# A change to a kernel

A Trainium2 kernel in raw Bass. Each change is traced through the code before it is run; then its result is given, and at the end why.

## The inputs

The reference program's inputs, by name, type and shape:

~~~text
x: float32 [6250, 256]
src: int32 [100000]
dst: int32 [100000]
L0_gnn_W: float32 [256, 256]
L0_gnn_att_src: float32 [8, 32]
L0_gnn_att_dst: float32 [8, 32]
L0_gnn_bias: float32 [256]
L0_mix_wq: float32 [256, 256]
L0_mix_bq: float32 [256]
L0_mix_wk: float32 [256, 256]
L0_mix_bk: float32 [256]
L0_mix_wv: float32 [256, 256]
L0_mix_bv: float32 [256]
L0_mix_wo: float32 [256, 256]
L0_mix_bo: float32 [256]
L0_ffn_Wr: float32 [256, 8]
L0_ffn_br: float32 [8]
L0_ffn_W1: float32 [8, 256, 512]
L0_ffn_b1: float32 [8, 512]
L0_ffn_W2: float32 [8, 512, 256]
L0_ffn_b2: float32 [8, 256]
L0_ffn_gamma: float32 [256]
L0_ffn_beta: float32 [256]
~~~

## The kernel

This version passes the check below. Parts that the changes do not touch are left out, as marked.

~~~python
from contextlib import ExitStack
import concourse.bass as bass
from concourse import mybir
F32 = mybir.dt.float32
I32 = mybir.dt.int32
BF16 = mybir.dt.bfloat16
ALU = mybir.AluOpType
ACT = mybir.ActivationFunctionType
AX_X = mybir.AxisListType.X
P = 128
N, D = 6250, 256
HEADS, FH = 8, 32
EDGES = 100000
# ... lines 14 to 22 left out
NT = -(-N // P)
# ... lines 24 to 27 left out
HW = D + 2 * HEADS
QUAD = 4
BODY = 4 * QUAD
ET = 784
EP = ET * P
STEPS = ET + NT - 1
BODIES = STEPS // BODY
SC = -(-STEPS // P)
SW = SC * P
WHOLE = EDGES // P
NB = NT - 1
CH = 112
CL = EP // CH
SUMS = (0, 1, 3, 4)
AD_AT = 448
# ... lines 43 to 48 stand in the diff
              gamma, beta, out, table, src_pad, dst_pad, asrc_tab, smax_tab, xn_d, xa_d, dst_rows, spread):
    with ExitStack() as ctx:
        def sb(name, shape, dt=F32):
            return ctx.enter_context(nc.sbuf_tensor(name, shape, dt))
        def sem(name):
            return ctx.enter_context(nc.semaphore(name))
        bank = [ctx.enter_context(nc.psum_tensor(f"bank{i}", [P, 512], F32)) for i in range(8)]
        xT = sb("xT", [P, C * NP])
        xTv = xT[:].rearrange("p (c n) -> p c n", c=C)
        acc = sb("acc", [P, NT * ROW])
        accx = acc[:, 0:NT * D].rearrange("p (n f) -> p n f", f=D)
        accv = acc[:].rearrange("p (n f) -> p n f", f=ROW)
        aa = sb("aa", [P, NT * 24])
        aav = aa[:].rearrange("p (n k) -> p n k", k=24)
        mr = sb("mr", [P, NT * 2])
        mrv = mr[:].rearrange("p (n k) -> p n k", k=2)
        ident = sb("ident", [P, P])
        iota_f = sb("iota_f", [P, P])
        ones = sb("ones", [P, P])
        zeros = sb("zeros", [P, D])
        headmask = sb("headmask", [P, P])
# ... lines 70 to 76 stand in the diff
        bet = sb("bet", [P, D])
        wrs = sb("wrs", [P, C, EXPERTS])
        brow_aa = sb("brow_aa", [1, SW], I32)
        brow_acc = sb("brow_acc", [1, SW], I32)
        dl = sb("dl", [P, SW])
        srci = sb("srci", [P, SW], I32)
        idx = sb("idx", [P, BODY], I32)
        kb = sb("kb", [P, C, HEADS])
        m_sb = sb("m_sb", [P, C, D])
# ... lines 86 to 92 stand in the diff
        def area(size, parts=P, ints=False):
            a = at[0]
            at[0] += size
# ... lines 96 to 102 stand in the diff
        pad_i = area(2 * (EP - EDGES), 1, True).rearrange("p (k e) -> p k e", k=2)
        rows_i = area(2 * SW, ints=True).rearrange("p (k c e) -> p k c e", k=2, c=SC)
        rows_f = area(2 * SW).rearrange("p (k c e) -> p k c e", k=2, c=SC)
        dlb = area(SW // 2).bitcast(BF16).rearrange("p (c e) -> p c e", c=SC)
        stats = area(48).rearrange("p (t k) -> p t k", k=6)
        mv = [area(16).rearrange("p (t k) -> p t k", k=2) for _ in range(2)]
        rstd = [area(8) for _ in range(2)]
        attb = area(2 * D).rearrange("p (k f) -> p k f", k=2)
        xs = [area(D) for _ in range(2)]
# ... lines 112 to 118 stand in the diff
        oh = [area(QUAD * P).rearrange("p (t d) -> p t d", t=QUAD) for _ in range(4)]
        oht = [area(QUAD * P).rearrange("p (t e) -> p t e", t=QUAD) for _ in range(2)]
        away = [area(QUAD * P).rearrange("p (t d) -> p t d", t=QUAD) for _ in range(2)]
        dlr = area(BODY * P // 2).bitcast(BF16).rearrange("p (t e) -> p t e", t=BODY)
        et, el = area(QUAD * HEADS).rearrange("p (t k) -> p t k", t=QUAD), area(QUAD * HEADS).rearrange("p (t k) -> p t k", t=QUAD)
        eu = [area(QUAD * HEADS).rearrange("p (t k) -> p t k", t=QUAD) for _ in range(2)]
        ev = area(QUAD * HEADS).rearrange("p (t k) -> p t k", t=QUAD)
        kxs = area(2 * D).rearrange("p (c n) -> p c n", c=C)
        ea, eb, ph, qn = area(2 * D), area(2 * D), area(2 * D), area(2 * D)
        xg = area(2 * D).rearrange("p (t f) -> p t f", f=D)
        xr, xo = area(2 * D).rearrange("p (t f) -> p t f", f=D), area(2 * D).rearrange("p (t f) -> p t f", f=D)
        rq, rq2, rqx = area(16), area(16), area(2 * D)
        kvg, ksum = area(C * D).rearrange("p (m f) -> p m f", m=C), area(C)
        gT, kvm, ksr = area(C * D), area(C * P).rearrange("p (m f) -> p m f", m=C), area(D, 1)
        at[0] = 0
        ys = [area(2 * D).rearrange("p (t f) -> p t f", f=D) for _ in range(2)]
        xa = [area(2 * D).rearrange("p (t f) -> p t f", f=D) for _ in range(2)]
        st2 = area(12).rearrange("p (t k) -> p t k", k=6)
        ab2 = [area(4).rearrange("p (t k) -> p t k", k=2) for _ in range(2)]
        mv2 = [area(4).rearrange("p (t k) -> p t k", k=2) for _ in range(2)]
# ... lines 139 to 146 left out
        zt, ot = ([area(D) for _ in range(2)] for _ in range(2))
        yb = [dl[:, D * k:D * k + D] for k in range(2)]
        st3, mv3 = area(6), area(2)
        const, ld, pads, padded, wts, w_att = (sem(n) for n in ("const", "ld", "pads", "padded", "weights", "w_att"))
        setup_dve, setup_pe, rows_got, watt = (sem(n) for n in ("setup_dve", "setup_pe", "rows_got", "watt"))
        x_in, x_rest = [sem(f"x_in{i}") for i in range(2)], sem("x_rest")
        rstd_made, rstd2_made, rstd3_made = (sem(n) for n in ("rstd_made", "rstd2_made", "rstd3_made"))
        stat, xs_made, xn_made, xs_turned, xts_out, xts_kept = (sem(n) for n in ("stat", "xs_made", "xn_made", "xs_turned", "xts_out", "xts_kept"))
        h_made, ht_out, aa_kept, gen_zero = (sem(n) for n in ("h_made", "ht_out", "aa_kept", "gen_zero"))
        xn_stored = [sem(f"xn_stored{i}") for i in range(2)]
        stored = [sem(f"table_stored{i}") for i in range(2)]
        rows_turned, srci_made, shift_dve, shift_pe, sm_ready, shift_ready = (sem(n) for n in ("rows_turned", "srci_made", "shift_dve", "shift_pe", "sm_ready", "shift_ready"))
# ... lines 159 to 165 stand in the diff
        added = [sem(f"added{t}") for t in range(QUAD)]
        et_made, el_made, away_made, dlr_used, ksum_added, dlb_made, dst_rows_out = (
            sem(n) for n in ("et_made", "el_made", "away_made", "dlr_used", "ksum_added", "dlb_made", "dst_rows_out"))
        dlr_in = [sem(f"dlr_in{j}") for j in range(4)]
        got = [sem(f"gathered{i}") for i in range(BODY)]
        xg_in, kx_out, k_made, k_out, phi_made, g_made = (sem(n) for n in ("xg_in", "kx_out", "k_made", "k_out", "phi_made", "g_made"))
        m_dve, m_pe = sem("m_dve"), sem("m_pe")
        xr_in, q_made, q_out, phiq_made, norm_made, norm_dve, rq_made, rqx_made, rq_spread, qn_made, att_made, xo_made, xo_stored, xo_free = (
            sem(n) for n in ("xr_in", "q_made", "q_out", "phiq_made", "norm_made", "norm_dve", "rq_made", "rqx_made",
                             "rq_spread", "qn_made", "att_made", "xo_made", "xo_stored", "xo_free"))
        den_done, x1_dve, x1_scaled, ab_made, x1_made, y_made, y_turned, y_out, y_used = (sem(n) for n in ("den_done", "x1_dve", "x1_scaled", "ab_made", "x1_made", "y_made", "y_turned", "y_out", "y_used"))
        xa_in = [sem(f"xa_in{i}") for i in range(2)]
        route_dve, route_pe, route_act, picked, w1_in, w2_in, w2_scaled = (
            sem(n) for n in ("route_dve", "route_pe", "route_act", "picked", "w1_in", "w2_in", "w2_scaled"))
        hid_made, hid_out, moe_made, yb_made, yb_full, z_made, z_dve, zn_made, zg_made, out_made = (
            sem(n) for n in ("hid_made", "hid_out", "moe_made", "yb_made", "yb_full", "z_made", "z_dve", "zn_made", "zg_made", "out_made"))
        out_stored = [sem(f"out_stored{i}") for i in range(2)]
# ... lines 183 to 195 left out
        def exact_maxima_pool(pool):
            dst_flat, src_flat = dst_pad.rearrange("t e -> (t e)"), src_pad.rearrange("t e -> (t e)")
            pool.wait_ge(zeroed, 7)
# ... lines 199 to 207 left out
            pool.sem_inc(gen_pool, 1)
# ... lines 209 to 219 left out
            pool.sem_inc(gen_pool, 1)
# ... lines 221 to 240 left out
        def exact_maxima_dve(dve, linker):
# ... lines 242 to 251 left out
            then(dve.tensor_copy(ends[:, 1, :], f_dst[:, CL - 1:CL].broadcast_to([CH, HEADS])))
            dve.tensor_copy(ends[:, 2, :], f_dst[:, 0:1].broadcast_to([CH, HEADS]))
# ... lines 254 to 277 left out
        settled = sem("settled")
        def settle(eng):
            eng.sem_inc(settled, 1)
        def blocks_of(engine, starts, width, k, n):
            return nc.values_load_multi_w_load_instructions(
                starts[0:1, bass.ds(k, n)], engines=[engine], min_val=0, max_val=NB * width,
                skip_runtime_bounds_check_because="a block is the sum of NB comparisons, times width")[1]
        def rows_of(t, i, n=1):
            return t[bass.ds(i * P, n * P), :].rearrange("(n p) f -> p n f", p=P)
        @block.sync
        def _(sp):
            with nc.allow_non_contiguous_dma(reason="the last destination of each edge tile"):
                sp.dma_start(ld_i, dst[0:WHOLE * P].rearrange("(t e) -> e t", e=P)[P - 1:P, :]).then_inc(ld, 16)
            for k in range(2):
                sp.dma_start(accx[:, 8 * k:8 * k + 8, :], rows_of(x, 8 * k, 8)).then_inc(x_in[k], 16)
            for k, (a, b) in enumerate(((src, src_pad), (dst, dst_pad))):
                flat = b.rearrange("t e -> (t e)")
                sp.dma_start(flat[0:EDGES].rearrange("(a b) -> a b", a=32), a.rearrange("(a b) -> a b", a=32)).then_inc(padded, 16)
                if k == 0:
                    sp.wait_ge(pads, 2)
# ... lines 298 to 305 stand in the diff
                sp.dma_start(t[:], w.rearrange("(a f) -> a f", a=1).broadcast_to([P, D])).then_inc(out_stored[k], 16)
            for k, w in enumerate((g_as, g_ad)):
                sp.dma_start(attb[:, k, :], w.rearrange("(a h) f -> a (h f)", a=1).broadcast_to([P, D])).then_inc(stored[k], 16)
            sp.dma_start(accx[:, 16:NT - 1, :], rows_of(x, 16, NT - 17)).then_inc(x_rest, 16)
            sp.wait_ge(const, CONSTS)
            sp.dma_start(accx[0:LAST, NT - 1, :], x[(NT - 1) * P:N, :]).then_inc(x_rest, 16)
            def store(u, h):
                g = 2 * u + h
                sp.wait_ge(ht_out, 8 * (g + 1) + 2)
                sp.dma_start(rows_of(table, 8 * g, 8), ht[:, 8 * h:8 * h + 8, 0:ROW]).then_inc(stored[h], 16)
                sp.wait_ge(xn_made, 8 * (g + 1))
                sp.wait_ge(xn_stored[h], 16 * u + 16)
                sp.dma_start(rows_of(xn_d, 8 * g, 8), accx[:, bass.ds(8 * g, 8), :]).then_inc(xn_stored[h], 16)
            for h in range(2):
                sp.sem_inc(xn_stored[h], 16)
# ... lines 321 to 324 left out
            sp.dma_start(table[(NT - 1) * P:NP, :], ht[:, 0, 0:ROW]).then_inc(stored[0], 16)
# ... lines 326 to 338 left out
            def att(r, w=2):
                sp.wait_ge(xo_made, r + 1)
                if w == 2:
                    sp.dma_start(xr, rows_of(x, 2 * r, 2)).then_inc(xr_in, 16)
                else:
                    sp.dma_start(xr[0:LAST, 0, :], x[(NT - 1) * P:N, :]).then_inc(xr_in, 16)
                sp.wait_ge(xo_made, r + 2)
                if w == 2:
                    sp.dma_start(rows_of(xa_d, 2 * r, 2), xo).then_inc(xo_stored, 16)
                else:
                    sp.dma_start(xa_d[(NT - 1) * P:NP, :], xo[:, 0, :]).then_inc(xo_stored, 16)
                sp.wait_ge(xo_stored, 16 * (r + 1))
                sp.sem_inc(xo_free, 1)
# ... lines 352 to 354 left out
            with sp.Fori(0, PAIRS) as r:
                att(r)
            att(PAIRS, 1)
# ... lines 358 to 369 left out
            for e in range(TOPK):
# ... lines 371 to 375 left out
                sp.dma_start(b2s[:, e, :], b2[pick, :].broadcast_to([P, D])).then_inc(w2_in, 16)
# ... lines 377 to 385 left out
        def _(pool):
            n = [0]
            def link(ins):
                n[0] += 1
                ins.then_inc(const, 1)
                pool.wait_ge(const, n[0])
            pool.memset(pad_i[:, 0, :], 0).then_inc(pads, 1)
            pool.memset(pad_i[:, 1, :], PAD_DST).then_inc(pads, 1)
            link(pool.memset(ones[:], 1.0))
            pool.memset(half[:], -0.5)
            link(pool.memset(zeros[:], 0.0))
            link(pool.memset(ident[:], 0.0))
            link(pool.affine_select(out=ident[:], in_=ident[:], compare_op=ALU.not_equal, fill=1.0, base=0,
                                    pattern=[[-1, P]], channel_multiplier=1))
            link(pool.iota(place[:], [[0, 1]], base=0, channel_multiplier=1, allow_small_or_imprecise_dtypes=True))
            link(pool.iota(bnum, [[0, 1]], base=1, channel_multiplier=1, allow_small_or_imprecise_dtypes=True))
            link(pool.iota(bthr, [[0, 1]], base=P, channel_multiplier=P, allow_small_or_imprecise_dtypes=True))
            link(pool.iota(stepk, [[1, SW]], base=0, channel_multiplier=0, allow_small_or_imprecise_dtypes=True))
            link(pool.iota(kcol, [[P, SC]], base=0, channel_multiplier=1, allow_small_or_imprecise_dtypes=True))
            link(pool.iota(iota_f[:], [[1, P]], base=0, channel_multiplier=0, allow_small_or_imprecise_dtypes=True))
            link(pool.memset(headmask[:], 0.0))
            for k in range(P // FH):
                last = pool.memset(headmask[FH * k:FH * k + FH, FH * k:FH * k + FH], 1.0)
            link(last)
            link(pool.memset(kbmask[:], 0.0))
# ... lines 411 to 413 left out
            link(last)
            link(pool.memset(accx[:, NT - 1, :], 0.0))
            assert n[0] == CONSTS, n[0]
            def deviation(g, h, width=8):
                pool.wait_ge(stat, 3 * g + 3)
                pool.tensor_tensor(rstd[h][:, 0:width], mv[h][:, 0:width, 1], half[:, 0:width], ALU.pow).then_inc(rstd_made, 1)
            for k, t in enumerate((dst_pad, src_pad)):
                deviation(k, k)
                if k == 0:
                    pool.wait_ge(setup_dve, 8)
                    pool.wait_ge(padded, 64)
                for c in range(SC):
# ... lines 426 to 432 stand in the diff
            def zero(u, h):
                pool.wait_ge(xn_stored[h], 16 * u + 32)
                g = 2 * u + h
                pool.memset(accx[:, 8 * g:8 * g + 8, :], 0.0).then_inc(zeroed, 1)
            pool.sem_inc(aa_kept, 16)
            with pool.Fori(0, 2) as u:
                for h in range(2):
                    for j in range(8):
                        keep(16 * u + 8 * h + j, 8 * h + j)
                    deviation(2 * u + 2 + h, h)
            for j in range(8):
                keep(32 + j, j)
# ... lines 445 to 455 left out
            pool.memset(acc[:, (NT - 1) * D:], 0.0).then_inc(zeroed, 1)
# ... lines 457 to 460 left out
            pool.sem_inc(sm_ready, 1)
# ... lines 462 to 471 left out
            with pool.Fori(0, BODIES) as i:
                gathers(i)
            pool.sem_inc(x1_made, 2)
# ... lines 475 to 507 left out
            pool.sem_inc(out_made, 2)
# ... lines 509 to 513 left out
        def _(act):
            act.sem_inc(xts_out, 2)
            act.sem_inc(xts_kept, 2)
            act.sem_inc(ht_out, 2)
# ... lines 518 to 523 left out
            def h_out(i, j, q, u, first):
# ... lines 525 to 528 left out
                act.copy(ht[:, j, :], bank[2 + q][:, 0:HW]).then_inc(ht_out, 1)
# ... lines 530 to 549 left out
            def load_dlr(q, j):
                act.wait_ge(dlr_used, q + 1)
                act.dma_start(dlr[:, QUAD * (j % 4):QUAD * (j % 4) + QUAD, :],
                              dst_rows[bass.ds(QUAD * q, QUAD), :].rearrange("(a t) e -> a t e", a=1).broadcast_to([P, QUAD, P])).then_inc(dlr_in[j % 4], 16)
# ... lines 554 to 558 left out
            def one_hots(q, j, u):
# ... lines 560 to 564 left out
                act.activation(oh[j % 4], away[1], ACT.Relu, bias=ones[:, 0:1], scale=-1.0).then_inc(oh_made, 1)
                act.wait_ge(dlr_used, q + 1 + 4)
                act.wait_ge(ad_made, q + 1)
                act.activation(oht[j % 2], away[0], ACT.Relu, bias=ones[:, 0:1], scale=-1.0).then_inc(oht_made, 1)
# ... lines 569 to 576 left out
            def kv_h0(r, w=2):
                n = w * P
                act.wait_ge(k_made, r + 1)
                act.copy(kxs[:, :, 0:n], xTv[:, :, bass.ds(2 * P * r, n)]).then_inc(kx_out, 1)
            def kv_h1(r, w=2):
                act.wait_ge(k_made, r + 2)
                act.wait_ge(phi_made, r + 1)
                act.activation(ea[:, 0:w * D], bank[5][:, 0:w * D], ACT.Exp)
                act.activation(eb[:, 0:w * D], bank[5][:, 0:w * D], ACT.Relu).then_inc(k_out, 1)
            def att_h0(r, w=2):
                n = w * P
                act.wait_ge(q_made, r + 1)
                act.wait_ge(phiq_made, r + 1)
                for m in range(C):
                    sl = slice(m * 2 * P, m * 2 * P + n)
                    act.activation(ea[:, sl], bank[5][:, sl], ACT.Exp, bias=bqs[:, m:m + 1])
                    last = act.activation(eb[:, sl], bank[5][:, sl], ACT.Relu, bias=bqs[:, m:m + 1])
                last.then_inc(q_out, 1)
            def att_h1(r, w=2):
                act.wait_ge(rq_made, r + 1)
                act.wait_ge(rq_spread, r + 1)
                act.copy(rqx[:, 0:w * D].rearrange("p (k f) -> p k f", f=FH),
                         rq[:, 0:w * HEADS].unsqueeze(2).broadcast_to([P, w * HEADS, FH])).then_inc(rqx_made, 1)
            def body(i, early, late, left=2):
                for j in range(4):
                    q = 4 * i + j
                    if j in early:
                        early[j]()
                    if left:
                        one_hot_far(q + 4)
                    if left or j < 2:
                        p_of(q + 2, j + 2)
                    if left:
                        stage(q + 2, j + 2)
                        one_hots(q + 4, j, i + 1)
                        if left > 1:
                            load_dlr(q + 8, j)
                    if j in late:
                        late[j]()
            act.sem_inc(dlr_used, 4)
            act.sem_inc(p_made, 2)
            act.sem_inc(oht_made, 1)
            act.sem_inc(oh_made, 1)
            act.sem_inc(k_out, 1)
            act.sem_inc(q_out, 1)
            act.wait_ge(dst_rows_out, 16)
            for q in range(4):
                load_dlr(q, q)
            for q in range(4):
                one_hot_far(q)
                one_hots(q, q, 0)
                load_dlr(q + 4, q)
                if q >= 2:
                    p_of(q - 2, q - 2)
# ... lines 631 to 643 stand in the diff
                act.copy(xTv[:, :, bass.ds(2 * P * r, w * P)],
                         bank[q][:].rearrange("p (c n) -> p c n", c=C)[:, :, 0:w * P]).then_inc(y_out, 1)
            def normalize(r, q, w=2):
                act.wait_ge(ab_made, 3 * r + 3 + 3)
                act.wait_ge(y_used, r + 1)
                for t in range(w):
                    x1 = accv[:, bass.ds(2 * r + t, 1), 0:D].rearrange("p a f -> p (a f)")
                    last = act.activation(ys[q][:, t, :], x1, ACT.Identity, bias=ab2[q][:, t, 1:2], scale=ab2[q][:, t, 0:1])
                last.then_inc(y_made, 1)
            act.sem_inc(y_out, 2)
            act.sem_inc(y_made, 2)
            normalize(0, 0)
# ... lines 656 to 672 left out
            act.sem_inc(hid_out, 4)
# ... lines 674 to 677 left out
        def _(pe):
            pe.wait_ge(const, CONSTS)
            pe.wait_ge(setup_dve, 1)
            cut = (0, 400, WHOLE)
            for k in range(2):
                last = pe.matmul(bank[k][0:NB, 0:cut[k + 1] - cut[k]], ones[0:1, 0:NB], ld_f[0:1, cut[k]:cut[k + 1]], start=True, stop=True)
            last.then_inc(setup_pe, 1)
            pe.wait_ge(setup_dve, 5)
            for k in range(2):
                pe.matmul(bank[2 + k][0:1, 0:SW // 2], ones[0:NB, 0:1], moved[:, k * SW // 2:(k + 1) * SW // 2], start=True, stop=True)
            for c in range(SC):
                last = pe.matmul(bank[4][:, c:c + 1], moved[:, c * P:c * P + P], ones[0:NB, 0:1], start=True, stop=True)
            last.then_inc(setup_pe, 1)
            pe.sem_inc(xs_turned, 2)
            pe.sem_inc(h_made, 4)
# ... lines 693 to 700 left out
            def project(i, q, k):
                pe.wait_ge(xts_out, i + 1 + 2)
                pe.wait_ge(ht_out, i + 1)
                for c in range(C):
                    last = pe.matmul(bank[2 + q][:, 0:HW], xts[k][:, c, :], wg[:, c, :], start=(c == 0), stop=(c == C - 1))
# ... lines 706 to 723 left out
            for k in (1, 0):
                for c in range(SC):
                    b = 2 * k + c // 4
                    last = pe.transpose(bank[b][:, c % 4 * P:c % 4 * P + P], rows_f[:, k, c, :], ident[:])
                last.then_inc(rows_turned, 1)
            pe.wait_ge(shift_dve, 2)
            pe.transpose(bank[4][0:16, 0:P], ext, ident[:]).then_inc(shift_pe, 1)
            pe.wait_ge(shift_dve, 4)
            pe.matmul(bank[4][:, 128:144], ones[0:16, :], exd, start=True, stop=True).then_inc(shift_pe, 1)
            pe.wait_ge(shift_dve, 8)
            general = pe.value_load(flag[0:1, 0:1], min_val=0, max_val=1)
            with pe.If(general):
                exact_maxima_pe(pe)
# ... lines 737 to 742 stand in the diff
            def spread_ad(q, j, b):
                pe.wait_ge(oht_made, q + 1 + 1)
                if not (isinstance(q, int) and q < 2):
                    pe.wait_ge(eu_made, q - 1)
                for t in range(QUAD):
                    o = AD_AT + 16 * t
                    last = pe.matmul(bank[2 if j % 2 == 0 else 7][:, o:o + 16], oht[j % 2][:, t, :], aa[:, 8:][:, bass.ds(b[t], 16)], start=True, stop=True)
                last.then_inc(ad_made, 1)
            def sum_up(q, j):
                pe.wait_ge(oh_made, q + 1 + 1)
                pe.wait_ge(weighed, q + 1)
                for t in range(QUAD):
                    pe.wait_ge(added[t], q + 4 if t < QUAD - 1 else q + 5)
                    last = pe.matmul(bank[SUMS[t]][:, 0:ROW], oh[j % 4][:, t, :], gath[:, 4 * (j % 4) + t, :], start=True, stop=True)
                last.then_inc(summed, 1)
            def kv_h0(r, ts, w=2):
                pe.wait_ge(kx_out, r + 1)
                pe.wait_ge(k_out, r + 1)
# ... lines 761 to 767 stand in the diff
                    last.then_inc(k_made, 1)
            def kv_h2(r, w=2):
                k = P if w == 2 else LAST
                pe.wait_ge(phi_made, r + 2)
                pe.wait_ge(xg_in, 16 * r + 16)
                for m in range(C):
                    for t in range(w):
                        pe.matmul(bank[6][:, m * D:m * D + D], ph[0:k, t * D + m * P:t * D + m * P + P], xg[0:k, t, :],
                                  start=False, stop=(w == 1 and m == C - 1))
                for m in range(C):
                    for t in range(w):
                        last = pe.matmul(bank[5][:, m:m + 1], ph[0:k, t * D + m * P:t * D + m * P + P], ones[0:k, 0:1],
                                         start=(t == 0), stop=(t == w - 1))
                last.then_inc(g_made, 1)
            def m_stage():
# ... lines 783 to 790 left out
                for m in range(C):
                    o = bank[5][:, m * P:m * P + P]
                    pe.matmul(o, bvs[0:1, m * P:m * P + P], ksr[0:1, m * P:m * P + P], start=True, stop=False)
# ... lines 794 to 801 left out
            def att_h0(r, w=2):
                n = w * P
                pe.wait_ge(q_out, r + 1)
                if not (isinstance(r, int) and r == 0):
                    pe.wait_ge(xo_made, r)
                for m in range(C):
                    for c in range(C):
                        last = pe.matmul(bank[5][:, m * 2 * P:m * 2 * P + n], wqs[:, c, m * P:m * P + P], xTv[:, c, bass.ds(2 * P * r, n)],
                                         start=(c == 0), stop=(c == C - 1))
                last.then_inc(q_made, 1)
            def att_h1(r, w=2):
                pe.wait_ge(phiq_made, r + 2)
                for t in range(w):
                    for m in range(C):
                        last = pe.matmul(bank[5][:, 8 * t:8 * t + 8], ph[:, m * 2 * P + t * P:m * 2 * P + t * P + P], kb[:, m, :],
                                         start=(m == 0), stop=(m == C - 1))
                last.then_inc(norm_made, 1)
            def att_h2(r, w=2):
                pe.wait_ge(rqx_made, r + 1)
                pe.wait_ge(qn_made, r + 1)
                for m in range(C):
                    for t in range(w):
                        last = pe.transpose(bank[6][:, m * 2 * P + t * P:m * 2 * P + t * P + P], rqx[:, t * D + m * P:t * D + m * P + P], ident[:])
                last.then_inc(rq_spread, 1)
            def att_h3(r, rqs, w=2):
                pe.wait_ge(qn_made, r + 2)
                pe.wait_ge(rq_made, rqs)
# ... lines 829 to 835 stand in the diff
            def body(i, hooks, last=False):
                b = blocks_of(mybir.EngineType.PE, brow_aa, 24, BODY * i + 3 * QUAD, QUAD if last else BODY)
                for j in range(4):
                    q = 4 * i + j
                    if not (last and j >= 1):
                        spread_ad(q + 3, j + 3, b[QUAD * j:QUAD * j + QUAD])
                    if not (last and j == 3):
                        sum_up(q + 1, j + 1)
                    if j in hooks:
                        hooks[j]()
            b = blocks_of(mybir.EngineType.PE, brow_aa, 24, 0, 3 * QUAD)
            for q in range(3):
                spread_ad(q, q, b[QUAD * q:QUAD * q + QUAD])
            sum_up(0, 0)
            def ks(r, w=2):
                return {2 + t: lambda t=t: kv_h0(r, (t,), w) for t in range(w)}
            body(0, ks(0))
            with pe.Fori(1, PAIRS) as i:
                body(i, {**ks(i), 1: lambda: kv_h2(i - 1)})
            body(PAIRS, {**ks(PAIRS, 1), 1: lambda: kv_h2(PAIRS - 1)})
# ... lines 856 to 868 stand in the diff
            def turn_y(r, q, w=2):
                pe.wait_ge(y_made, r + 1 + 2)
                pe.wait_ge(y_out, r + 1)
                for c in range(C):
                    for t in range(w):
                        last = pe.transpose(bank[q][:, c * D + t * P:c * D + t * P + P], ys[q][:, t, c * P:c * P + P], ident[:])
                last.then_inc(y_turned, 1)
                k = P if w == 2 else LAST
                for t in range(w):
                    last = pe.matmul(bank[2][0:1, 0:D], ones[0:k, 0:1], ys[q][0:k, t, :], start=False, stop=(w == 1))
                last.then_inc(y_used, 1)
            with pe.Fori(0, PAIRS // 2) as u:
# ... lines 881 to 884 left out
            for c in range(C):
                last = pe.matmul(bank[3][:, c:c + 1], mrow[0:1, c * P:c * P + P], ones[0:1, 0:1], start=True, stop=True)
# ... lines 887 to 892 left out
            pe.matmul(bank[3][:, 32:36], ones[0:1, :], sel, start=True, stop=True).then_inc(route_pe, 1)
# ... lines 894 to 917 left out
        def _(dve):
# ... lines 919 to 952 left out
            dve.wait_ge(const, CONSTS)
            dve.wait_ge(setup_pe, 1)
            cut = (0, 400, WHOLE)
            for k in range(2):
                last = dve.tensor_scalar(before[:, cut[k]:cut[k + 1]], bank[k][0:NB, 0:cut[k + 1] - cut[k]], bthr, None, ALU.is_lt)
            then(last)
            then(dve.tensor_reduce(cnt, before, AX_X, ALU.add))
            then(dve.tensor_add(key, cnt, bnum))
            then(dve.tensor_scalar(moved, stepk, key, None, ALU.is_ge))
            dve.wait_ge(setup_pe, 2)
            for k in range(2):
                for t, width in ((brow_aa, 24), (brow_acc, ROW)):
                    dve.tensor_scalar(t[0:1, k * SW // 2:(k + 1) * SW // 2], bank[2 + k][0:1, 0:SW // 2], float(width), None, ALU.mult)
            then(dve.tensor_copy(bcol, bank[4][:, 0:SC]))
# ... lines 967 to 969 left out
            dve.wait_ge(wts, 16 * WEIGHTS)
            for k in range(2):
                dve.wait_ge(stored[k], 16)
                last = dve.tensor_mul(prod[:, k, :, :], wg[:, :, 0:D], attb[:, k:k + 1, :].broadcast_to([P, C, D]))
# ... lines 974 to 988 left out
            dve.wait_ge(rows_got, 16 * 2 * SC)
            dve.tensor_copy(rows_f[:, 0, :, :], rows_i[:, 0, :, :])
            for c in range(SC):
# ... lines 992 to 995 left out
            for k, t in ((1, dl), (0, srci)):
                dve.wait_ge(rows_turned, 2 - k)
                dve.tensor_copy(t[:, 0:512], bank[2 * k][:])
                last = dve.tensor_copy(t[:, 512:SW], bank[2 * k + 1][:, 0:SW - 512])
# ... lines 1000 to 1011 left out
            dve.tensor_copy(sm, exb[:, 0:8].unsqueeze(1).broadcast_to([P, NT, HEADS]))
# ... lines 1013 to 1015 left out
            dve.wait_ge(zeroed, 7)
# ... lines 1017 to 1025 left out
            dve.memset(ksum, 0.0).then_inc(ksum_zero, 1)
            dve.wait_ge(ksum_zero, 1)
            for t in range(QUAD):
                dve.sem_inc(added[t], 4 if t < QUAD - 1 else 5)
            dve.sem_inc(et_made, 2)
            dve.sem_inc(el_made, 2)
            dve.sem_inc(ksum_added, 2)
            for t in (phi_made, phiq_made, qn_made, xo_made, xo_free):
                dve.sem_inc(t, 1)
            def weigh(q, j):
# ... lines 1036 to 1038 left out
                dve.tensor_mul(h, h, g[:, :, D:ROW].unsqueeze(3).broadcast_to([P, QUAD, HEADS, FH])).then_inc(weighed, 1)
# ... lines 1040 to 1066 left out
            def kv_h1(r, w=2):
                dve.wait_ge(k_out, r + 2)
                dve.wait_ge(g_made, r + 1)
                dve.scalar_tensor_tensor(out=ph[:, 0:w * D], in0=ea[:, 0:w * D], scalar=1.0, in1=eb[:, 0:w * D],
                                         op0=ALU.min, op1=ALU.add).then_inc(phi_made, 1)
            def kv_h2(r):
                dve.wait_ge(g_made, r + 2)
                dve.wait_ge(ksum_added, r + 2)
                dve.tensor_add(ksum, ksum, bank[5][:, 0:C]).then_inc(ksum_added, 1)
            def m_stage():
# ... lines 1077 to 1086 left out
                then(dve.tensor_mul(kvm, bank[5][:, 0:D].rearrange("p (m f) -> p m f", m=C), headmask[:].unsqueeze(1).broadcast_to([P, C, P])))
                dve.wait_ge(m_pe, 3)
                then(dve.tensor_copy(m_sb[:], bank[6][:].rearrange("p (m f) -> p m f", m=C)))
            def att_h1(r, w=2):
                n = w * P
                dve.wait_ge(q_out, r + 2)
                dve.wait_ge(qn_made, r + 1)
                dve.scalar_tensor_tensor(out=halves(ph, n), in0=halves(ea, n), scalar=1.0, in1=halves(eb, n),
                                         op0=ALU.min, op1=ALU.add).then_inc(phiq_made, 1)
            def att_h2(r, w=2):
                dve.wait_ge(norm_made, r + 1)
                then = linker(norm_dve, r)
                then(dve.tensor_scalar(rq2[:, 0:8 * w], bank[5][:, 0:8 * w], NORM_EPS, None, ALU.add))
                dve.reciprocal(rq[:, 0:8 * w], rq2[:, 0:8 * w]).then_inc(rq_made, 1)
            def att_h3(r, w=2):
                n = w * P
                dve.wait_ge(rq_spread, r + 2)
                dve.wait_ge(att_made, r + 1)
                dve.tensor_mul(halves(qn, n), halves(ph, n), halves(bank[6], n)).then_inc(qn_made, 1)
            def att_h4(r, w=2):
                dve.wait_ge(att_made, r + 2)
                dve.wait_ge(xr_in, 16 * r + 16)
                dve.wait_ge(xo_free, r + 1)
                dve.tensor_add(xo[:, 0:w, :], bank[5][:, 0:w * D].rearrange("p (t f) -> p t f", f=D), xr[:, 0:w, :]).then_inc(xo_made, 1)
            def body(i, hooks, last=False):
                b = blocks_of(mybir.EngineType.DVE, brow_acc, ROW, BODY * i, BODY)
                for j in range(4):
                    q = 4 * i + j
                    more = not (last and j >= 2)
                    score_and_add(q + 2 if more else None, j + 2, i + (j + 2) // 4, q, b[QUAD * j:QUAD * j + QUAD])
                    if j in hooks:
                        hooks[j]()
                    if more:
                        weigh(q + 2, j + 2)
            for q in range(2):
                score_and_add(q, q, 0, None, None)
# ... lines 1123 to 1142 stand in the diff
            then(dve.tensor_scalar(den, den, 1e-30, None, ALU.max))
            then(dve.reciprocal(den, den))
            def scale(r, w=2):
                t1 = accv[:, bass.ds(2 * r, w), :]
                h = t1[:, :, 0:D].rearrange("p t (k f) -> p t k f", f=FH)
                dve.tensor_mul(h, h, t1[:, :, D:ROW].unsqueeze(3).broadcast_to([P, w, HEADS, FH])).then_inc(x1_scaled, 1)
            def statistics2(r, q, w=2):
                then = linker(x1_dve, 3 * r)
                dve.wait_ge(x1_made, r + 1 + 2)
                settle(dve)
                for t in range(w):
                    last = dve.bn_stats(st2[:, t, :], accv[:, bass.ds(2 * r + t, 1), 0:D].rearrange("p a f -> p (a f)"))
                then(last)
# ... lines 1156 to 1169 left out
            dve.sem_inc(ab_made, 3)
# ... lines 1171 to 1202 left out
            then(dve.tensor_add(rt[:, 0:8], bank[3][0:1, 16:24], brs[:]))
# ... lines 1204 to 1227 left out
            dve.sem_inc(z_made, 2)
# ... lines 1229 to 1251 left out
_SCRATCH = [("table", (NP, ROW), F32), ("src_pad", (ET, P), I32), ("dst_pad", (ET, P), I32), ("asrc_tab", (NP, HEADS), F32),
            ("smax_tab", (NP, HEADS), F32), ("xn_d", (NP, D), F32), ("xa_d", (NP, D), F32), ("dst_rows", (SW, P), BF16)]
# ... lines 1254 to 1270 left out
~~~

## The check

Each version is built for the chip and then run in the instruction-level simulator with its race detector on. The run must end, and the outputs must be finite and agree with the reference within bounds. A version can fail by a data race, a semaphore race, a deadlock, NaN or inf, wrong values, a read of memory that it has not written, or a refusal by the build. The simulator fills memory that was never written with NaN and refuses most reads of bytes that still belong to an earlier tile.

## Change 1, to the kernel above

~~~diff
--- before.py
+++ after.py
@@ -43,6 +43,7 @@
 PAIRS = NT // 2
 FJ = HIDDEN // P
 EJ = TOPK * FJ
+THIRD = 65
 PAD_DST = NP - 1
 assert STEPS == BODIES * BODY and NT % 16 == 1 and BODIES >= 2 * PAIRS + 4 and CL % 16 == 0
 def gps_layer(nc, x, src, dst, gW, g_as, g_ad, g_bias, wq, bq, wk, bk, wv, bv, wo, bo, Wr, br, W1, b1, W2, b2,
@@ -70,7 +71,9 @@
         kbmask = sb("kbmask", [P, C, HEADS])
         wg = sb("wg", [P, C, HW])
         wqs, wks, wvs, wos = (sb(n, [P, C, D]) for n in ("wqs", "wks", "wvs", "wos"))
-        bks, bvs, bos, gbs, bsum = (sb(n, [1, D]) for n in ("bks", "bvs", "bos", "gbs", "bsum"))
+        bvs = sb("bvs", [1, D])
+        bk_parts, bsum_parts = (sb(n, [THIRD, D], BF16) for n in ("bk_parts", "bsum_parts"))
+        part_ones = sb("part_ones", [THIRD, P], BF16)
         brs = sb("brs", [1, EXPERTS])
         bqs = sb("bqs", [P, C])
         gam = sb("gam", [P, D])
@@ -86,7 +89,7 @@
         half = sb("half", [P, 8])
         place = sb("place", [P, 1])
         flag = sb("flag", [1, 1], I32)
-        WORK = 17072
+        WORK = 15760
         work = sb("work", [P, WORK])
         worki = work[:].bitcast(I32)
         at = [0]
@@ -96,7 +99,9 @@
             assert at[0] <= WORK, at[0]
             return (worki if ints else work)[0:parts, a:a + size]
         ld_i, ld_f = area(WHOLE, 1, True), area(WHOLE, 1)
-        before, stepk, moved = area(WHOLE, NB), area(SW, NB), area(SW, NB)
+        ht = area(16 * HW).rearrange("p (t f) -> p t f", f=HW)
+        htf = ht.rearrange("p t f -> p (t f)")[0:NB, :]
+        before, stepk, moved = htf[:, 0:WHOLE], htf[:, WHOLE:WHOLE + SW], htf[:, WHOLE + SW:WHOLE + 2 * SW]
         kcol, bcol, tcol, tcol_i = area(SC), area(SC), area(SC), area(SC, ints=True)
         b128 = area(SC)
         bthr, bnum, cnt, key = area(1, NB), area(1, NB), area(1, NB), area(1, NB)
@@ -112,7 +117,8 @@
         xts = [area(D).rearrange("p (c n) -> p c n", c=C) for _ in range(4)]
         prod = area(2 * C * D).rearrange("p (k c f) -> p k c f", k=2, c=C)
         ext, exb, exm, exr, exd = area(16), area(16), area(8), area(1, 16), area(16, 16)
-        ht = area(16 * HW).rearrange("p (t f) -> p t f", f=HW)
+        bks, bos, gbs, bsum, rest = (area(D, THIRD) for _ in range(5))
+        part = area(D // 2, THIRD).bitcast(BF16)
         sm = area(NT * HEADS).rearrange("p (n k) -> p n k", k=HEADS)
         at[0] = 0
         gath = area(BODY * ROW).rearrange("p (t f) -> p t f", f=ROW)
@@ -159,7 +165,7 @@
         gen_dve, gen_pe, gen_pool, gen_dma, gen_copy, gen_copy2, gen_got, gen_put, gen_scan, gen_done = (
             sem(n) for n in ("gen_dve", "gen_pe", "gen_pool", "gen_dma", "gen_copy", "gen_copy2", "gen_got", "gen_put",
                              "gen_scan", "gen_done"))
-        zeroed, ksum_zero = sem("zeroed"), sem("ksum_zero")
+        zeroed, ksum_zero, parts_made = sem("zeroed"), sem("ksum_zero"), sem("parts_made")
         idx_staged, oh_made, oht_made, ad_made, eu_made, eu_pos, p_made, weighed, summed = (
             sem(n) for n in ("idx_staged", "oh_made", "oht_made", "ad_made", "eu_made", "eu_pos", "p_made",
                              "weighed", "summed"))
@@ -298,8 +304,10 @@
                 sp.dma_start(flat[EDGES:EP].rearrange("(a b) -> a b", a=1), pad_i[:, k, :]).then_inc(padded, 16)
             for t, w in ((wg[:, :, 0:D], gW), (wks[:], wk), (wqs[:], wq), (wvs[:], wv), (wos[:], wo), (wrs[:], Wr)):
                 sp.dma_start(t, w.rearrange("(c p) f -> p c f", p=P)).then_inc(wts, 16)
-            for t, w in ((bks, bk), (bvs, bv), (bos, bo), (gbs, g_bias), (brs, br)):
+            for t, w in ((bvs, bv), (brs, br)):
                 sp.dma_start(t[:], w.rearrange("(a f) -> a f", a=1)).then_inc(wts, 16)
+            for t, w in ((bks, bk), (bos, bo), (gbs, g_bias)):
+                sp.dma_start(t, w.rearrange("(a f) -> a f", a=1).broadcast_to([THIRD, D])).then_inc(wts, 16)
             with nc.allow_non_contiguous_dma(reason="256 numbers"):
                 sp.dma_start(bqs[:], bq.rearrange("(c p) -> p c", p=P)).then_inc(wts, 16)
             for k, (t, w) in enumerate(((gam, gamma), (bet, beta))):
@@ -426,7 +434,20 @@
                     pool.indirect_dma_start(out=rows_i[:, 1 - k, c, :], out_offset=None, in_=t[:, :],
                                             in_offset=bass.IndirectOffsetOnAxis(ap=tcol_i[:, c:c + 1], axis=0)).then_inc(rows_got, 16)
             pool.wait_ge(wts, 16 * WEIGHTS)
-            pool.tensor_add(bsum[:], bos[:], gbs[:]).then_inc(const, 1)
+            pool.wait_ge(rows_got, 16 * 2 * SC)
+            link(pool.tensor_add(bsum, bos, gbs))
+            pool.memset(part_ones[:], 1.0)
+            pool.memset(bk_parts[:], 0.0)
+            link(pool.memset(bsum_parts[:], 0.0))
+            for b, parts in ((bks, bk_parts), (bsum, bsum_parts)):
+                left = b
+                for row in (0, 32, 64):
+                    link(pool.tensor_copy(part, left))
+                    link(pool.tensor_copy(parts[row:row + 1, :], part[row:row + 1, :]))
+                    if row < 64:
+                        link(pool.tensor_sub(rest, left, part))
+                        left = rest
+            pool.sem_inc(parts_made, 1)
             def keep(i, j):
                 pool.wait_ge(ht_out, i + 1 + 2)
                 pool.tensor_copy(aav[:, bass.ds(i, 1), 0:16], ht[:, j:j + 1, D:HW]).then_inc(aa_kept, 1)
@@ -631,13 +652,13 @@
                     stage(q - 2, q - 2)
             body(0, {2: lambda: kv_h0(0)}, {})
             with act.Fori(1, PAIRS) as i:
-                body(i, {0: lambda: kv_h1(i - 1), 2: lambda: kv_h0(i)}, {})
-            body(PAIRS, {0: lambda: kv_h1(PAIRS - 1), 2: lambda: kv_h0(PAIRS, 1)}, {})
-            body(PAIRS + 1, {0: lambda: kv_h1(PAIRS, 1)}, {})
+                body(i, {2: lambda: kv_h0(i)}, {0: lambda: kv_h1(i - 1)})
+            body(PAIRS, {2: lambda: kv_h0(PAIRS, 1)}, {0: lambda: kv_h1(PAIRS - 1)})
+            body(PAIRS + 1, {}, {0: lambda: kv_h1(PAIRS, 1)})
             A = PAIRS + 2
             with act.Fori(0, PAIRS) as r:
-                body(A + r, {0: lambda: att_h0(r)}, {1: lambda: att_h1(r)})
-            body(A + PAIRS, {0: lambda: att_h0(PAIRS, 1)}, {1: lambda: att_h1(PAIRS, 1)}, left=1)
+                body(A + r, {}, {0: lambda: att_h0(r), 2: lambda: att_h1(r)})
+            body(A + PAIRS, {}, {0: lambda: att_h0(PAIRS, 1), 2: lambda: att_h1(PAIRS, 1)}, left=1)
             body(BODIES - 1, {}, {}, left=0)
             def y_evac(r, q, w=2):
                 act.wait_ge(y_turned, r + 1)
@@ -737,6 +758,7 @@
             pe.wait_ge(shift_ready, 1)
             pe.sem_inc(summed, 4)
             pe.sem_inc(ad_made, 2)
+            pe.wait_ge(parts_made, 1)
             pe.matmul(bank[6][:], zeros[:, 0:P], zeros[:].unsqueeze(1).broadcast_to([P, C, D]), start=True, stop=False)
             for t in (k_made, g_made, rq_spread, att_made):
                 pe.sem_inc(t, 1)
@@ -761,7 +783,7 @@
                 pe.wait_ge(ksum_added, r + 2)
                 for t in ts:
                     o = bank[5][:, t * D:t * D + D]
-                    pe.matmul(o, ones[0:1, :], bks[0:1, :], start=True, stop=False)
+                    pe.matmul(o, part_ones[:], bk_parts[:], start=True, stop=False)
                     for c in range(C):
                         last = pe.matmul(o, kxs[:, c, t * P:t * P + P], wks[:, c, :], start=False, stop=(c == C - 1))
                 if ts[-1] == w - 1:
@@ -829,7 +851,7 @@
                 pe.wait_ge(xo_made, r + 1)
                 for t in range(w):
                     o = bank[5][:, t * D:t * D + D]
-                    pe.matmul(o, ones[0:1, :], bsum[0:1, :], start=True, stop=False)
+                    pe.matmul(o, part_ones[:], bsum_parts[:], start=True, stop=False)
                     for m in range(C):
                         last = pe.matmul(o, qn[:, m * 2 * P + t * P:m * 2 * P + t * P + P], m_sb[:, m, :], start=False, stop=(m == C - 1))
                 last.then_inc(att_made, 1)
@@ -856,13 +878,13 @@
             body(PAIRS + 1, {1: lambda: kv_h2(PAIRS, 1), 2: m_stage, 3: lambda: att_h0(0)})
             A = PAIRS + 2
             def att(r, w=2, w_next=2):
-                return {0: lambda: att_h1(r, w), 1: lambda: att_h3(r - 1, r + 1), 2: lambda: att_h2(r, w), 3: lambda: att_h0(r + 1, w_next)}
-            body(A, {**att(0), 1: lambda: None})
+                return {0: lambda: att_h2(r - 1), 1: lambda: att_h1(r, w), 2: lambda: att_h3(r - 1, r + 1), 3: lambda: att_h0(r + 1, w_next)}
+            body(A, {1: lambda: att_h1(0), 3: lambda: att_h0(1)})
             with pe.Fori(1, PAIRS - 1) as r:
                 body(A + r, att(r))
             body(A + PAIRS - 1, att(PAIRS - 1, 2, 1))
             body(A + PAIRS, {**att(PAIRS, 1), 3: lambda: None})
-            body(BODIES - 1, {1: lambda: att_h3(PAIRS, PAIRS + 1, 1)}, last=True)
+            body(BODIES - 1, {0: lambda: att_h2(PAIRS, 1), 2: lambda: att_h3(PAIRS, PAIRS + 1, 1)}, last=True)
             pe.wait_ge(added[QUAD - 1], STEPS // QUAD + 5)
             pe.matmul(bank[2][0:1, 0:D], zeros[:, 0:1], zeros[:, 0:D], start=True, stop=False)
             pe.sem_inc(y_used, 2)
@@ -1123,20 +1145,23 @@
                 weigh(q, q)
             body(0, {})
             with dve.Fori(1, PAIRS) as i:
-                body(i, {0: lambda: kv_h1(i - 1), 2: lambda: kv_h2(i - 1)})
-            body(PAIRS, {0: lambda: kv_h1(PAIRS - 1), 2: lambda: kv_h2(PAIRS - 1)})
+                body(i, {1: lambda: kv_h1(i - 1), 2: lambda: kv_h2(i - 1)})
+            body(PAIRS, {1: lambda: kv_h1(PAIRS - 1), 2: lambda: kv_h2(PAIRS - 1)})
             def end_of_kv():
                 kv_h2(PAIRS)
                 m_stage()
-            body(PAIRS + 1, {0: lambda: kv_h1(PAIRS, 1), 2: end_of_kv})
+            body(PAIRS + 1, {1: lambda: kv_h1(PAIRS, 1), 2: end_of_kv})
             A = PAIRS + 2
             def att(r, w=2):
-                return {0: lambda: att_h1(r, w), 1: lambda: att_h2(r, w), 2: lambda: att_h4(r - 1), 3: lambda: att_h3(r, w)}
-            body(A, {**att(0), 2: lambda: None})
+                def phi():
+                    att_h3(r - 1)
+                    att_h1(r, w)
+                return {1: phi, 2: lambda: att_h2(r, w), 3: lambda: att_h4(r - 1)}
+            body(A, {1: lambda: att_h1(0), 2: lambda: att_h2(0)})
             with dve.Fori(1, PAIRS) as r:
                 body(A + r, att(r))
             body(A + PAIRS, att(PAIRS, 1))
-            body(BODIES - 1, {2: lambda: att_h4(PAIRS, 1)}, last=True)
+            body(BODIES - 1, {1: lambda: att_h3(PAIRS, 1), 3: lambda: att_h4(PAIRS, 1)}, last=True)
             dve.wait_ge(added[QUAD - 1], STEPS // QUAD + 5)
             then = linker(den_done)
             den = accv[:, :, D:ROW]
~~~

### Trace

1. Hunks in order.
- `THIRD = 65` is added.
- `bks, bos, gbs, bsum` leave their own tensors; `bk_parts`, `bsum_parts` and `part_ones` (bf16, 65 partitions) appear.
- `WORK` goes from 17072 to 15760.
- `ht` moves to the front of the setup layout and shares bytes with `before, stepk, moved`.
- The old `ht` place now holds `bks, bos, gbs, bsum, rest, part`.
- A semaphore `parts_made` is added. Three bias DMAs broadcast to 65 rows.
- Pool waits `rows_got` and splits each bias into three bf16 parts.
- ACT, PE and DVE hooks of the key/value and attention stages move. PE waits `parts_made`, and the two bias matmuls use K=65 in bf16.

2. Space. NT=49, ET=784, STEPS=832, SC=7, SW=896, C=2, HW=272 and ROW=264 (`g[:, :, D:ROW]` spreads over 8 heads).
- Setup words: 1562 for `ld`, ht 4352 → 5914, columns 28+7+4 → 5953, pad 704 → 6657, rows 3584 → 10241, dlb 448 → 10689, stats/mv/rstd 96 → 10785, attb 512, xs 512, xts 1024, prod 1024 → 13857, ext group 57 → 13914, five biases 1280 → 15194, part 128 → 15322, sm 392 → 15714. This is below 15760.
- Edge layout: gath 4224, oh 2048, oht 1024, away 1024, dlr 1024, e-tiles 160, kxs 512, ea..qn 2048, xg 512, xr/xo 1024, rq 32, rqx 512, kvg/ksum 514, gT/kvm/ksr 1024, in all 15682. It fits.
- Part of the third layout is left out, so its sum cannot be formed.

3. Do the aliases fit inside `ht`? 781+2·896=2573 ≤ 4352. DVE reads `before` and `stepk` before `moved` exists. PE reads `moved` in its setup matmuls, and its `project` matmuls come later on the same queue; the Trainium skill's tensor-engine page says matmuls start and complete in program order. ACT's `act.copy(ht[:, j, :], bank[2 + q]...)` takes its input from `project`, so the `ht` write follows those reads.

4. Bias split. WEIGHTS: the two loops issue 2+3=5 DMAs, as the former loop did. Pool passes `wts`, adds over 65 rows, zeroes both part tensors, then goes through rows 0, 32, 64. `part` is the rounded bf16, `parts[row]` receives it, and `rest` becomes the remainder, in place on the second trip. Every dependent operation is in `link`, which waits on `const`. With `n` past CONSTS, the `wait_ge(const, CONSTS)` elsewhere stay satisfied. All other rows are zero, so `part_ones` times the parts gives the sum of three pieces, about 24 bits. Start partitions 0, 32, 64 are legal, and output remains fp32 PSUM with `start=True`.

5. Can `parts_made` deadlock? Pool needs only `wts` and `rows_got` beyond its earlier waits; the `rows_got` DMAs are its own. PE reaches the wait after `shift_ready`, while Pool passed this code before every `keep`. It closes. Later overwriting, such as DVE's `ksum` memset at word 14656 inside `gbs`, follows `zeroed` ≥ 7; Pool's `acc` memset comes after the split.

6. New overlap: `oh` is words 4224–6272, over `ht` slots 9–15 (1562–5914). The last full store of those slots is a DMA signalling `stored[1]`. Could ACT write `oh` first? Some of ACT's own waits before `oh` are in lines 530–549 and 560–564, left out, and the general gate before edge work is too. `gath` also lies over `ht`, but gathers read `table`, so they need those stores. Likewise `dlr` (8320–9344) lies over `rows_f[:, 0]` (8449–9345), read by PE transposes; `act.wait_ge(dst_rows_out, 16)` alone does not show that order. These two stay unproved either way.

7. Key/value schedule, middle trip i. ACT `kv_h1(i-1)` now follows its j=0 work: `one_hots(4i+4)` wants `ad_made` ≥ 4i+5, met at initial 2 plus spreads 0..4i+2, done in the previous body. DVE j=1 scores 4i+3 (spread at PE j=0) and adds 4i+1 (summed at PE j=0), then phi waits `k_out` ≥ i+1. PE j=1 first sums 4i+2, whose weigh is DVE j=0, then waits phi. PE j=2 waits `ksum_added` ≥ i+2 from DVE j=2, which needs only PE j=1. No cycle. The first trip i=1 and the tail bodies 24 and 25 follow the same order.

8. Attention, body A+r. PE j0 `att_h2(r-1)`: `rqx_made` ≥ r from the previous ACT late 2, `qn_made` ≥ r (initial 1). DVE j1 `att_h3(r-1)`: `rq_spread` ≥ r+1 from j0, `att_made` ≥ r. Then `att_h1(r)`: `q_out` ≥ r+2 from ACT late 0, `qn_made` ≥ r+1 just made. PE j1 norm, DVE j2 reciprocal, ACT late 2 rqx (`rq_spread` ≥ r+1, present). PE j2 `att_h3(r-1, r+1)`: `rq_made` ≥ r+1, `xo_made` ≥ r. DVE j3 `att_h4(r-1)`; PE j3 `att_h0(r+1)` waits `xo_made` ≥ r+1. All counts are met in order.

9. Trip r=0 drops `att_h2` and `att_h3` from PE, so `att_h0(1)` waits only `xo_made` ≥ 1 (initial) and `q_out` ≥ 2. Can it overwrite bank 5 while DVE reads the norm? Before the hook, PE runs `sum_up(4A+4)`, waiting `weighed` ≥ 4A+5. DVE's `weigh(4A+4)` follows hook 2, where `then(dve.tensor_scalar(rq2...` links completion of the bank-5 read. That weighed wait orders it.

10. Buffers: `ph` is overwritten by `att_h1(r)` after `att_h3(r-1)` and its `qn_made` wait. `rq` is rewritten after `rq_spread`, which implies the rqx copy. bank 6 is rewritten after `qn_made`. `qn` is rewritten after `att_made`.

11. End: PAIRS=24, A=26, body 50 runs `att(24, 1)`. Body 51 runs PE `att_h2(24)` at 0 and `att_h3` with `rq_made` ≥ 25 (reached in body 50), DVE `att_h3` at 1 and `att_h4` at 3. SP's `xo_made` waits still match the totals.

12. The printed lines show consistent counts, legal operands and two fitting layouts. The riskiest visible access is `att_h0(1)` on bank 5, closed by `pe.wait_ge(weighed, q + 1)`. Remaining risk is a race of `oh` or `dlr` with late readers of `ht` or `rows_f`, and the unseen third layout. The forecast is a pass.

Verdict before the run: it passes the check (chance of passing: 67 in 100).

### Result

The version passed the check.

## Why change 1 passed

A near version failed with a data race:

~~~text
RaceCondition: Serialization hazard (Pool instruction with Q7 core 2 reading SBUF partitions 32-47 then Pool instruction with Q7 core 0 reading SBUF partitions 32-47): the earlier instruction completes at semaphore $108 >= 224 and engine Pool has only waited for $108 >= 0 when the current instruction issues; two Q7 cores both reading, or both writing, the same 16 SBUF partitions at the same time can corrupt data and hang the Pool engine (seen on trn2 hardware). Make the Pool engine wait for the earlier instruction's completion before it issues the current one.
Earlier instruction:
[cut]
~~~

From that version to this one:

~~~diff
--- before.py
+++ after.py
@@ -435,4 +435,5 @@
                                             in_offset=bass.IndirectOffsetOnAxis(ap=tcol_i[:, c:c + 1], axis=0)).then_inc(rows_got, 16)
             pool.wait_ge(wts, 16 * WEIGHTS)
+            pool.wait_ge(rows_got, 16 * 2 * SC)
             link(pool.tensor_add(bsum, bos, gbs))
             pool.memset(part_ones[:], 1.0)
~~~

The place most easily broken is the new three-way bias split on Pool. `pool.tensor_copy(parts[row:row + 1, :], part[row:row + 1, :])` starts at partitions 0, 32 and 64. In a Pool compute instruction the Q7 cores count from the operand's start partition, so at row 32 core 0 reads partitions 32-47. `link` orders the split's own copies through `const`, but never waits for the earlier `indirect_dma_start` instructions.

Those complete on `rows_got`, whose total is 16·2·7 = 224, the value the message asks for. The near version had Pool waiting only for 0. The instruction listings are cut, so the pair is likely the last row gather (core 2 reading 32-47) and the row-32 copy (core 0). `pool.wait_ge(rows_got, 16 * 2 * SC)` is the only differing line. It makes Pool wait for every gather before the split.

The deciding rule comes from the message: two cores reading, or both writing, the same 16 partitions need a completion wait between them. The Trainium skill's GPSIMD page supports the base: consecutive Pool instructions are no barrier between cores.

The earlier kernel had no such wait before its `tensor_add(bsum[:], bos[:], gbs[:])`. That add starts at partition 0 on one row, so its core 0 stays on partitions 0-15. How the near version behaves on a chip was not run.

The trace in hindsight. The forecast was right. The layouts (15714 and 15682 words), the hook counts in steps 7 and 8, and the bank 5 order in step 9 recount correctly. The trace missed the deciding hazard: step 4 checked the copies' start partitions and `link` but not which Q7 core serves rows 32 and 64, and step 5 used `rows_got` only for deadlock. Step 6 rested on left-out lines for `oh` and `dlr`; the simulator reported no race there. Step 2 left the third layout open; the build accepted it.

To carry over. When a change adds Pool compute operands that start above partition 0, recount which Q7 core serves each 16 partitions, and check that Pool has waited for the completion of every earlier Pool instruction in which a different core reads the same 16 partitions that the new one reads, or writes the same 16 that it writes, indirect DMAs included, even where no data is shared.
